# A change to a kernel

A Trainium2 kernel in raw Bass. Each change is traced through the code before it is run; then its result is given, and at the end why.

## The inputs

The reference program's inputs, by name, type and shape:

~~~text
x: float32 [4, 512, 128]
ctx_1024: float32 [4, 32, 128]
L0_xattn_wq: float32 [128, 128]
L0_xattn_bq: float32 [128]
L0_xattn_wk: float32 [128, 128]
L0_xattn_bk: float32 [128]
L0_xattn_wv: float32 [128, 128]
L0_xattn_bv: float32 [128]
L0_xattn_wo: float32 [128, 128]
L0_xattn_bo: float32 [128]
L0_ffn_Wr: float32 [128, 8]
L0_ffn_br: float32 [8]
L0_ffn_W_up: float32 [4, 128, 341]
L0_ffn_b_up: float32 [4, 341]
L0_ffn_W_down: float32 [8, 341, 128]
L0_ffn_b_down: float32 [8, 128]
L1_xattn_Wq: float32 [128, 128]
L1_xattn_Wkv: float32 [256, 128]
L1_xattn_Wout: float32 [128, 128]
L1_ffn_W1: float32 [8, 512, 128]
L1_ffn_b1: float32 [8, 512]
L1_ffn_W2: float32 [8, 128, 512]
L1_ffn_b2: float32 [8, 128]
~~~

## The kernel

This version passes the check below. Parts that the changes do not touch are left out, as marked.

~~~python
from contextlib import ExitStack
import numpy as np
import concourse.bass as bass
from concourse import mybir
B, SEQ, D = 4, 512, 128
KV = 32
P = 128
N_TOK = B * SEQ
TILES = N_TOK // P
TPB = SEQ // P
HEADS = (16, 8)
EXPERTS, GROUPS = 8, 4
CAP = N_TOK // EXPERTS
HALVES = CAP // P
# ... lines 15 to 26 left out
ROW = D + EXPERTS
SLOT_B = 16
BELOW = (SLOT_B - 1) / 2
ROUND = 1.5 * 2.0 ** 27
EPS = 1e-5
WARM0 = 6, 4
KEEP_RAMP = 8
Y_BUFFERS = 3
SPARSE = EXPERTS - 2
DENSE_GROUP = SPARSE // 2
# ... lines 37 to 43 stand in the diff
I16, I32, U32 = mybir.dt.int16, mybir.dt.int32, mybir.dt.uint32
ALU = mybir.AluOpType
ACT = mybir.ActivationFunctionType
X_AXIS = mybir.AxisListType.X
def columns(**widths):
    at, out = 0, {}
    for name, width in widths.items():
# ... lines 51 to 60 stand in the diff
    def __init__(self, engine, semaphore):
        self.engine, self.semaphore, self.count = engine, semaphore, 0
    def step(self, instruction):
        instruction.then_inc(self.semaphore, 1)
        self.count += 1
    def settle(self):
        self.engine.wait_ge(self.semaphore, self.count)
def build(nc, ins, out):
    with ExitStack() as ctx:
        def sb(name, shape, dt=F32):
            return ctx.enter_context(nc.sbuf_tensor(name, shape, dt))
        def sem(name):
            return ctx.enter_context(nc.semaphore(name))
        bank = [ctx.enter_context(nc.psum_tensor(f"bank{i}", [P, 512], F32)) for i in range(8)]
        TX = bank[0]
        ring = bank[1:4]
        score_bank = bank[4:6]
        ctx_bank, sum_bank = bank[6], bank[7]
# ... lines 79 to 82 left out
        dense_ring = bank[0], bank[1], bank[6], bank[7]
        dense_bank = (bank[3], bank[4], bank[0], bank[1]), (bank[7], bank[2], bank[0], bank[1])
        dispatch = nc.dram_tensor("dispatch_rows", [N_TOK, ROW], F32).ap()
        y = [nc.dram_tensor(f"y{i}", [N_TOK, D], F32).ap() for i in range(Y_BUFFERS)]
        c32 = sb("c32", [P, C32_W])
        csm = sb("csm", [P, CSM_W], F16)
        ident_bf = sb("ident_bf", [P, P], BF16)
        c16 = sb("c16", [P, C16_W], F16)
        kbits = sb("kbits", [P, STEPS * 8], I32)
        csum = sb("csum", [P, CSUM_W])
        def k32(name):
            return c32[:, C32[name][0]:C32[name][1]]
# ... lines 95 to 98 left out
        def k16(name):
            return c16[:, C16[name][0]:C16[name][1]]
# ... lines 101 to 103 left out
        rope = [sb(f"rope{a}", [P, 2, SEQ]) for a in range(2)]
# ... lines 105 to 135 left out
        q_ab = sb("q_ab", [P, 2, SEQ])
        q_a, q_b = q_ab[:, 0, :], q_ab[:, 1, :]
        q_t = [sb(f"q_t{i}", [P, SEQ]) for i in range(2)]
        q_tr = [sb(f"q_tr{i}", [P, SEQ], F32R) for i in range(2)]
        m_max = sb("m_max", [P, TPB, 16])
        m_hl = [sb(f"m_hl{i}", [P, TPB, 32], BF16) for i in range(2)]
        m_t = [sb(f"m_t{i}", [P, SEQ], BF16) for i in range(2)]
        probs_all = sb("probs", [P, 4, SEQ])
        probs = [probs_all[:, i, :] for i in range(4)]
        recip = sb("recip", [P, SEQ])
        recip_few = sb("recip_few", [P, P])
        att_t = [sb(f"att_t{i}", [P, SEQ]) for i in range(2)]
# ... lines 148 to 150 left out
        l_sum = sb("l_sum", [P, TILES])
        weight = sb("weight", [P, TILES, EXPERTS])
        cand = sb("cand", [P, EXPERTS, 8], I32)
        hit = [sb(f"hit{i}", [P, EXPERTS, 8]) for i in range(2)]
        above = sb("above", [P, CANDS, TILES, EXPERTS], BF16)
        picks = sb("picks", [P, 2, TILES + 1, EXPERTS], BF16)
# ... lines 157 to 163 stand in the diff
            "p (i k e) -> p i e k", i=2, e=EXPERTS)
        cand_hi = halves(cand[:, :, :], I16)[:, 0, :, :]
        hit_hi = [halves(hit[1][:, :, :], BF16)[:, i, :, :] for i in range(2)]
# ... lines 167 to 175 stand in the diff
        mid_last = (q_t[0], q_t[1], att_t[0], att_t[1])
        mid_one = sb("mid_one", [P, TILES, P])
        dense_gate = sb("dense_gate", [P, TILES, EXPERTS - SPARSE])
        def mid(b, f):
            if f == FT - 1:
                return mid_last[b][:, :]
# ... lines 182 to 186 left out
        y_back = (xn[:, :, :], probs_all[:, :, :].rearrange("p a n -> p (a n)").rearrange("p (t d) -> p t d", d=D))
# ... lines 188 to 191 left out
        expert_out = xn_t[:, :, :].rearrange("p (e h) d -> p e h d", h=HALVES)
        zero = sb("zero", [P, D])
        table_probe = sb("table_probe", [P, 8])
        load = {n: sem(f"load_{n}") for n in (
            "x0", "x1", "x2", "x3", "c32", "c32_first", "csm", "late", "kbits", "w_att0", "att1", "b_row",
# ... lines 197 to 206 left out
        class Attention:
            def __init__(self, a):
# ... lines 209 to 213 left out
                self.scale = float(D // self.heads) ** -0.5
# ... lines 215 to 240 left out
                self.out_psum = sem(f"out_psum_{a}")
                self.resid_done = sem(f"resid_done_{a}")
        att = [Attention(0), Attention(1)]
        bo_added = sem("bo_added")
        ident_ready = sem("ident_ready")
        router_psum, logit_ready, l_exp_ready = sem("router_psum"), sem("logit_ready"), sem("l_exp_ready")
# ... lines 247 to 253 stand in the diff
        gathered = [sem(f"gathered{i}") for i in range(SPARSE)]
        dense_up_psum, dense_mid, mid_ones = sem("dense_up_psum"), sem("dense_mid"), sem("mid_ones")
        dense_psum, dense_added = sem("dense_psum"), sem("dense_added")
        rows_psum, rows_t_ready = sem("rows_psum"), sem("rows_t_ready")
        up_psum, hidden_ready = sem("up_psum"), sem("hidden_ready")
        down_psum, expert_ready = sem("down_psum"), sem("expert_ready")
# ... lines 260 to 271 left out
        def counted_parts(s):
            cut = TILES // 2 if s < UPPER_STEPS else FIRST_WIDE
            return slice(0, cut), slice(cut, TILES)
        def tok(ap):
            return ap.rearrange("(p t) d -> p t d", t=TILES)
        def wait_tokens_early(engine, n, b, j=TPB - 1):
# ... lines 278 to 282 left out
        def wait_tokens_late(engine, n, b, j=TPB - 1):
# ... lines 284 to 289 left out
        def _(sp):
            def get(dst, src, name):
                sp.dma_start(dst, src).then_inc(load[name], 16)
# ... lines 293 to 298 left out
            get(c32[:, FIRST_W:C32_W], ins["c32"][:, FIRST_W:C32_W], "c32")
# ... lines 300 to 302 left out
            get(b_row[:, :], ins["b_row"][None, :].to_broadcast([P, D]), "b_row")
# ... lines 304 to 311 left out
            get(b2b[:, :, :], ins["b2"][None, :, :].to_broadcast([P, GEMMS, D]), "late")
            get(c16[:, :], ins["c16"], "late")
# ... lines 314 to 317 left out
            for i in range(Y_BUFFERS):
                sp.dma_start(tok(y[i]), zero[:, None, :].to_broadcast([P, TILES, D])).then_inc(y_init, 16)
            for b in range(B):
                span = slice(TPB * b, TPB * (b + 1))
                wait_tokens_late(sp, 1, b)
                sp.dma_start(tok(dispatch)[:, span, 0:D], xn[:, span, :]).then_inc(dispatched[0], 16)
            sp.wait_ge(weight_ready, 1)
            sp.dma_start(tok(dispatch)[:, :, D:ROW], weight[:, :, :]).then_inc(dispatched[1], 16)
            def wait_added(i):
                sp.wait_ge(added[i], 16 * HALVES * Y_OF.count(i))
            wait_added(0)
            sp.dma_start(y_back[0], tok(y[0])).then_inc(y_whole, 16)
            sp.wait_ge(expert_ready, HALVES * SPARSE)
# ... lines 331 to 335 left out
            sp.wait_ge(up_psum, SPARSE)
# ... lines 337 to 347 left out
        def pe_transpose_context(pe, L):
            pe.wait_ge(load["ctx"], 16)
            pe.wait_ge(load["c32_first"], 16)
            nc.tensor.transpose(score_bank[0][:, 0:P], ctx_rows[:, :], k32("ident")).then_inc(L.ctx_psum, 1)
        def pe_project_keys(pe, L):
            W = w_att[L.a]
            pe.wait_ge(load["w_att0" if L.a == 0 else "att1"], 16 * (1 + L.a))
# ... lines 355 to 363 left out
                    last = nc.tensor.matmul(L.v_bank[:, b * P:(b + 1) * P], k32("ones"), k32("bv"),
                                            start=False, stop=True)
            last.then_inc(L.v_psum, 1)
        def dve_rotate_keys(dve, chain, L):
# ... lines 368 to 371 left out
            dve.wait_ge(load["rope0" if L.a == 0 else "att1"], 32)
# ... lines 373 to 381 left out
        def dve_first_keys(dve, L):
            dve.wait_ge(load["c32_first"], 16)
            dve.wait_ge(L.k_rot_ready, 1)
            spread_keys(nc.vector, L, 0).then_inc(L.k_bd_dve, 1)
        def dve_values(dve, L):
            dve.wait_ge(load["c32"], 16)
# ... lines 388 to 390 left out
            nc.vector.tensor_tensor(v_bd[:, :, :], vp, mask, ALU.mult).then_inc(L.v_bd_ready, 1)
# ... lines 392 to 402 left out
                last = nc.tensor.transpose(dst[:, j * P:(j + 1) * P], xn[:, TPB * b + j, :], k32("ident"))
# ... lines 404 to 426 left out
        def pe_max_scores(pe, L, b, i):
            width = L.heads * KV
            per = 512 // width
            dst = pe_fill(pe, L, use_max(L, b) + i)
# ... lines 431 to 461 left out
        def pe_spread(pe, L, b):
            dst = last_sum if b == B - 1 else sum_bank
# ... lines 464 to 468 left out
        def act_spread(act, L, b):
# ... lines 470 to 472 left out
            nc.scalar.activation(recip[:, :], (last_sum if b == B - 1 else sum_bank)[:, :],
                                 ACT.Copy).then_inc(L.spread_ready, 1)
        def pe_values(pe, L, b):
# ... lines 476 to 478 left out
            for summing in (False, True):
                if summing:
                    dst = last_sum if last_batch else sum_bank
                    if 1 <= b < B - 1:
                        pe.wait_ge(L.resid_done, b)
                else:
                    dst = last_ctx if last_batch else ctx_bank
                    if 1 <= b < B - 1:
                        pe.wait_ge(L.att_ready, b)
                if summing:
                    pe.wait_ge(load["csum"], 16)
# ... lines 490 to 511 left out
                nc.tensor.matmul(dst[:, :], ksm("ones"), ksm("neg0"), start=True, stop=True)
        def pe_attention(pe, L, n, aside, ramp=None):
# ... lines 514 to 534 left out
            pe.wait_ge(load["csm"], 16)
# ... lines 536 to 589 left out
        def act_tokens(act, n, b, src):
            act.wait_ge(xn_psum[n], b + 1)
            nc.scalar.activation(xn_t[:, TPB * b:TPB * (b + 1), :].rearrange("p j t -> p (j t)"), src[:, :],
                                 ACT.Copy).then_inc(xn_t_ready[n], 1)
        def act_attention(act, L, n, ramp=None):
            def tokens(b):
                act_tokens(act, n, b, sum_bank if b == 1 else TX)
            def rounded_q(b):
                act.wait_ge(L.q_ready, b + 1)
                nc.scalar.activation(q_tr[b % 2][:, :], q_t[b % 2][:, :], ACT.Copy).then_inc(L.qr_ready, 1)
# ... lines 600 to 612 left out
            for b in range(B):
                rows_m = 2 * L.heads
                act.wait_ge(L.m_psum, b + 1)
                nc.scalar.activation(m_t[b % 2][0:rows_m, :], TX[:, :].bitcast(BF16)[0:rows_m, 0:SEQ],
                                     ACT.Copy).then_inc(L.m_t_ready, 1)
# ... lines 618 to 621 left out
                for g in range(L.hg):
# ... lines 623 to 626 left out
                    nc.scalar.activation(probs[v % 4][:, :], score_bank[v % 2][:, :], ACT.Exp,
                                         scale=L.scale).then_inc(L.probs_ready, 1)
# ... lines 629 to 643 left out
        def dve_attention(dve, chain, L, n, resid, early):
            cos, sin = rope[L.a][:, 0, :], rope[L.a][:, 1, :]
            def query(b):
# ... lines 647 to 649 left out
                for i, (dst, table) in enumerate(((q_a, cos), (q_b, sin))):
# ... lines 651 to 655 left out
                    if L.a == 0:
                        nc.vector.scalar_tensor_tensor(dst[:, :], src[:, :], b_col[:, i:i + 1], table,
                                                       ALU.add, ALU.mult).then_inc(read, 1)
                    else:
                        nc.vector.tensor_tensor(dst[:, :], src[:, :], table, ALU.mult).then_inc(read, 1)
# ... lines 661 to 680 left out
            def scale(b):
                dve.wait_ge(L.spread_ready, b + 1)
                nc.vector.tensor_tensor(att_t[b % 2][:, :], (last_ctx if b == B - 1 else ctx_bank)[:, :], recip[:, :],
                                        ALU.mult).then_inc(L.att_ready, 1)
# ... lines 685 to 726 left out
        def act_rough(act, n, b):
# ... lines 728 to 731 left out
            nc.scalar.activation(rstd[:, span], ln_s[:, span], ACT.Exp, scale=-0.5).then_inc(rough_ready, 1)
        def dve_refine(dve, chain, n, b, batches=1):
# ... lines 734 to 742 left out
            chain.step(nc.vector.scalar_tensor_tensor(r, a, 1.5, r, ALU.add, ALU.mult))
            chain.settle()
        def dve_normalise(x, n, t):
            nc.vector.tensor_scalar(xn[:, t, :], x[:, t, :], moments[:, t, 0:1], rstd[:, t:t + 1],
                                    ALU.subtract, ALU.mult).then_inc(xn_dve[n], 1)
        def pool_refine(pool, chain, n, b):
            ops = nc.gpsimd
            span = slice(TPB * b, TPB * (b + 1))
            r, a, v = rstd[:, span], ln_a[:, span], ln_v[:, span]
            pool.wait_ge(moments_ready[n], b + 1)
            chain.step(ops.tensor_scalar(v, moments[:, span, 1], EPS, -0.5, ALU.add, ALU.mult))
            pool.wait_ge(rough_ready, rough_count(n, b))
            chain.step(ops.tensor_tensor(a, r, r, ALU.mult))
            chain.settle()
            chain.step(ops.tensor_tensor(a, a, v, ALU.mult))
            chain.settle()
            chain.step(ops.tensor_scalar(a, a, 1.5, None, ALU.add))
            chain.settle()
            chain.step(ops.tensor_tensor(r, r, a, ALU.mult))
            chain.settle()
        def pool_centre(x, span):
            return nc.gpsimd.tensor_tensor(xn[:, span, :], x[:, span, :],
                                           moments[:, span, 0:1].to_broadcast([P, TPB, D]), ALU.subtract)
        def pool_normalise(pool, chain, x, n, b):
# ... lines 767 to 769 left out
            span = slice(TPB * b, TPB * (b + 1))
            chain.step(pool_centre(x, span))
            chain.settle()
            nc.gpsimd.tensor_tensor(xn[:, span, :], xn[:, span, :], rstd[:, span][:, :, None].to_broadcast([P, TPB, D]),
                                    ALU.mult).then_inc(xn_pool[n], 1)
        @block.gpsimd
        def _(pool):
# ... lines 777 to 782 left out
            for i in range(2):
                chain.settle()
                chain.step(P_.memset(hidden[i][BIAS_ROW:P, FT - 1, :], 1.0))
            chain.settle()
# ... lines 787 to 794 left out
            pool.wait_ge(load["c32_first"], 16)
# ... lines 796 to 801 left out
            pool.wait_ge(load["b_row"], 16)
            for b in range(B):
                P_.tensor_tensor(x_add[:, TPB * b:TPB * (b + 1), :], x_in[:, TPB * b:TPB * (b + 1), :],
                                 b_row[:, None, :].to_broadcast([P, TPB, D]), ALU.add).then_inc(bo_added, 1)
# ... lines 806 to 811 left out
            pool.wait_ge(att[1].k_bd_pool, 1 + B)
            for b in range(B):
                if b >= 1:
                    pool.wait_ge(mid_ones, b)
                P_.memset(mid(b, FT - 1)[BIAS_ROW:P, :], 1.0).then_inc(mid_ones, 1)
            def gather(e):
# ... lines 818 to 828 stand in the diff
                earlier = Y_OF[:e].count(Y_OF[e])
                first = earlier == 0
                if first:
                    pool.wait_ge(y_init, 16 * Y_BUFFERS)
                else:
                    pool.wait_ge(added[Y_OF[e]], 16 * HALVES * earlier)
                for h in range(HALVES):
                    c = h * EXPERTS + e
                    P_.indirect_dma_start(
                        y[Y_OF[e]],
                        bass.IndirectOffsetOnAxis(ap=slot_token[:, c:c + 1].bitcast(U32), axis=0),
                        expert_out[:, e, h, :], None,
                        compute_op=ALU.bypass if first else ALU.add).then_inc(added[Y_OF[e]], 16)
            pool.wait_ge(mid_ones, B)
            for e in range(SPARSE):
                gather(e)
            for e in range(SPARSE):
                add(e)
            pool.wait_ge(xn_dve[2], 2 * TPB)
            for b in range(2, B):
                span = slice(TPB * b, TPB * (b + 1))
# ... lines 850 to 853 left out
            def add_bias(b):
                P_.tensor_tensor(x_add[:, TPB * b:TPB * (b + 1), :].rearrange("p (g t) d -> p g t d", t=TPG),
                                 x_mid[:, TPB * b:TPB * (b + 1), :].rearrange("p (g t) d -> p g t d", t=TPG),
                                 c21[:, 2 * b:2 * b + 2, :][:, :, None, :].to_broadcast([P, 2, TPG, D]),
                                 ALU.add).then_inc(x3c_ready, 1)
            def final(b):
                span = slice(TPB * b, TPB * (b + 1))
# ... lines 861 to 864 left out
            for half in range(2):
                chain.step(P_.tensor_tensor(c21[:, 4 * half:4 * half + 4, :], c21[:, 4 * half:4 * half + 4, :],
                                            b2b[:, 4 * half:4 * half + 4, :], ALU.add))
            chain.settle()
# ... lines 869 to 873 left out
            pool_centre(x_mid, slice(TPB * (B - 2), TPB * (B - 1))).then_inc(xn_pool[3], 1)
# ... lines 875 to 880 left out
        def _(act):
            def get(dst, src, name):
                act.dma_start(dst, src).then_inc(load[name], 16)
# ... lines 884 to 887 left out
            get(c32[:, 0:FIRST_W], ins["c32"][:, 0:FIRST_W], "c32_first")
# ... lines 889 to 895 left out
            nc.scalar.activation(
                ctx_t[:, :, :, :],
                score_bank[0][:, 0:P].rearrange("p (b k) -> p b k", b=B)[:, :, None, :].to_broadcast([P, B, 4, KV]),
                ACT.Copy).then_inc(att[0].ctx_t_ready, 1)
            act_tokens(act, 0, 0, TX)
            act_rough(act, 0, 1)
            nc.scalar.activation(ident_bf[:, :], k32("ident"), ACT.Copy).then_inc(ident_ready, 1)
            act_attention(act, att[0], 0)
            def combined(g):
                act.wait_ge(w21_psum, g + 1)
                nc.scalar.activation(w21[:, g, :], w21_bank[g % 2][:, 0:D], ACT.Copy).then_inc(w21_ready, 1)
# ... lines 907 to 913 left out
            load_table(ACT.Silu)
            act.wait_ge(att[0].out_psum, B)
            for u in range(DENSE_UPS):
                b, f = u // FT, u % FT
                n = P if f < FT - 1 else F_LAST
# ... lines 919 to 932 stand in the diff
                    act.wait_ge(up_psum, e - 1)
                nc.scalar.activation(rows_t[e % 2][:, :], bank[e % 2][:, 0:CAP], ACT.Copy).then_inc(rows_t_ready, 1)
            copy_rows(0)
            for e in range(SPARSE):
                if e + 1 < SPARSE:
# ... lines 938 to 941 left out
                pair = bank[2 + 2 * (e % 2)], bank[3 + 2 * (e % 2)]
# ... lines 943 to 948 left out
            for g in range(GEMMS):
                half = g // 4
                nc.scalar.activation(c_one[half][:, g % 4, :], bank[4][:, half * D:(half + 1) * D], ACT.Copy,
                                     scale=k32("crow")[:, g:g + 1]).then_inc(c_one_ready, 1)
            combined(WHILE_LN)
            act_rough(act, 2, 0)
            def ramp(step):
                if step == 0:
                    act.wait_ge(w21_psum, GEMMS)
                    nc.scalar.activation(w21[:, WHILE_LN + 1:GEMMS, :].rearrange("p g d -> p (g d)"), bank[5][:, :],
                                         ACT.Copy).then_inc(w21_ready, 1)
                else:
                    half = step - 1
                    act.wait_ge(cb_psum, half + 1)
                    nc.scalar.activation(c21[:, 4 * half:4 * half + 4, :].rearrange("p g d -> p (g d)"),
                                         (ring[2], ctx_bank)[half][:, :], ACT.Copy).then_inc(c21_copied, 1)
            act_attention(act, att[1], 2, ramp)
            for b in range(2):
                act.wait_ge(fin_psum, b + 1)
                nc.scalar.activation(xn[:, TPB * b:TPB * (b + 1), :].rearrange("p j d -> p (j d)"), fin_bank[b][:, :],
                                     ACT.Copy).then_inc(fin_copied, 1)
# ... lines 970 to 974 left out
        def _(dve):
            chain = Chain(dve, dve_step)
            V = nc.vector
            dve.wait_ge(load["x0"], 16)
# ... lines 979 to 982 left out
            dve.wait_ge(load["x1"], 16)
            dve_moments(chain, 0, x_in, 1)
            dve_rotate_keys(dve, chain, att[0])
            def early0(step):
# ... lines 987 to 990 left out
                else:
                    dve.wait_ge(load[f"x{step}"], 16)
# ... lines 993 to 998 left out
            lp = bank[5][:, 0:TILES * EXPERTS].rearrange("p (t e) -> p t e", t=TILES)
            chain.step(V.tensor_reduce(l_max[:, :], lp, X_AXIS, ALU.max))
            chain.settle()
            V.tensor_tensor(logit[:, :, :], lp, l_max[:, :, None].to_broadcast([P, TILES, EXPERTS]),
                            ALU.subtract).then_inc(logit_ready, 1)
            dve.wait_ge(l_exp_ready, 1)
            chain.step(V.tensor_reduce(l_sum[:, :], l_exp[:, :, :], X_AXIS, ALU.add))
            chain.settle()
            chain.step(V.reciprocal(l_sum[:, :], l_sum[:, :]))
            chain.settle()
            V.tensor_tensor(weight[:, :, :], l_exp[:, :, :], l_sum[:, :, None].to_broadcast([P, TILES, EXPERTS]),
                            ALU.mult).then_inc(weight_ready, 1)
            dve.wait_ge(weight_ready, 1)
            dve.wait_ge(load["kbits"], 16)
            chain.step(V.tensor_copy(weight_hi[:, :, :], weight[:, :, :].bitcast(BF16)[:, :, 1:2 * EXPERTS:2]))
            between = {1: lambda: dve_values(dve, att[1])}
            for s in range(STEPS):
# ... lines 1016 to 1020 left out
                step_bits = (kbits[:, s * 8:(s + 1) * 8].bitcast(I16)[:, 1:16:2] if upper else
                             kbits[:, s * 8:(s + 1) * 8])[:, :, None].to_broadcast([P, 8, EXPERTS])
                tried_k = tried.rearrange("p e k -> p k e")
                if s == 0:
                    chain.step(V.tensor_copy(tried_k, step_bits))
                    chain.step(V.memset(base, 0.0))
                else:
                    chain.step(V.tensor_tensor(tried_k, base.bitcast(bits_type).rearrange("p e o -> p o e")
                                               .to_broadcast([P, 8, EXPERTS]), step_bits, ALU.bitwise_or))
                chain.settle()
                cf = tried_k[:, 1:8, :].bitcast(value_type)
                for part in counted_parts(s):
                    n = part.stop - part.start
                    V.tensor_tensor(above[:, :, part, :],
                                    tokens[:, None, part, :].to_broadcast([P, CANDS, n, EXPERTS]),
                                    cf[:, :, None, :].to_broadcast([P, CANDS, n, EXPERTS]),
# ... lines 1037 to 1040 left out
                cnt = bank[2][:, 0:CANDS * EXPERTS].rearrange("p (k e) -> p k e", k=CANDS)
                chain.step(V.scalar_tensor_tensor(found[s % 2].rearrange("p e k -> p k e")[:, 1:8, :], cnt, float(CAP), cf,
                                                  ALU.is_ge, ALU.mult))
                chain.settle()
                chain.step(V.tensor_reduce(after[(s + 1) % 2][:, :, 0:1], found[s % 2][:, :, :], X_AXIS, ALU.max))
                chain.settle()
            limit = hit_w[STEPS % 2][:, :, 0:1].rearrange("p e o -> p o e").to_broadcast([P, TILES, EXPERTS])
            V.tensor_tensor(picks[:, 0, 0:TILES, :], weight[:, :, :], limit, ALU.is_gt).then_inc(picks_ready, 1)
            V.tensor_tensor(picks[:, 1, 0:TILES, :], weight[:, :, :], limit, ALU.is_equal).then_inc(picks_ready, 1)
            dve.wait_ge(picks_ready, 2)
            chain.step(V.tensor_scalar(pos_far[:, :, :, :], picks[:, :, 0:TILES, :], -4096.0, 4096.0 - BELOW, ALU.mult, ALU.add))
            chain.settle()
            dve.wait_ge(prefix_ready, 1)
            pre = bank[5][:, 0:2 * (TILES + 1) * EXPERTS].rearrange("p (k t e) -> p k t e", k=2, t=TILES + 1)
            chain.step(V.tensor_tensor(pos_k[:, :, :, :], pre[:, :, 0:TILES, :], pos_far[:, :, :, :], ALU.add))
            chain.settle()
            chain.step(V.tensor_tensor(pos_k[:, 1, :, :], pos_k[:, 1, :, :],
                                       pre[:, 0, TILES:TILES + 1, :].to_broadcast([P, TILES, EXPERTS]), ALU.add))
            chain.settle()
            chain.step(V.tensor_tensor(pos_a[:, :, :], pos_k[:, 0, :, :], pos_k[:, 1, :, :], ALU.min))
            chain.settle()
            chain.step(V.tensor_scalar(pos_h[:, 0, :, :], pos_a[:, :, :], ROUND, ROUND, ALU.add, ALU.subtract))
# ... lines 1063 to 1090 stand in the diff
                    t = TPB * b + j
                    V.scalar_tensor_tensor(x_in[:, t, :], dense_bank[i][b][:, j * D:(j + 1) * D], dense_gate[:, t, i:i + 1],
                                           base[:, t, :], ALU.mult, ALU.add).then_inc(dense_added, 1)
            def scale_rows(e):
# ... lines 1095 to 1101 stand in the diff
            chain.settle()
            for b in range(B):
                dense_sum(0, b, x_mid)
            dve.wait_ge(dense_added, TILES)
            dense_sum(1, 0, x_in)
            for e in range(SPARSE - 1):
                scale_rows(e)
            dense_sum(1, 1, x_in)
            scale_rows(SPARSE - 1)
# ... lines 1111 to 1113 left out
            add_back(0, y_whole, slice(0, TILES))
            chain.settle()
            for i in range(2):
                add_back(1, y_half[i], slice(TILES // 2 * i, TILES // 2 * (i + 1)))
            chain.settle()
            def sum_up(b):
                span = slice(TPB * b, TPB * (b + 1))
                dve.wait_ge(y_loaded[b], 16)
                V.tensor_tensor(x_in[:, span, :], x_in[:, span, :], y_last(b), ALU.add).then_inc(x2_ready, 1)
# ... lines 1123 to 1139 left out
            for t in range(TILES - TPB, TILES):
                V.tensor_scalar(xn[:, t, :], x_mid[:, t, :], moments[:, t, 0:1], None,
                                ALU.subtract).then_inc(xn_dve[3], 1)
            dve_refine(dve, chain, 3, B - 2, 2)
            for b in (B - 2, B - 1):
                dve.wait_ge(x3c_ready, b + 1)
                dve.wait_ge(fin_psum, b + 1)
                for j in range(TPB):
# ... lines 1148 to 1151 left out
                    V.scalar_tensor_tensor(xn[:, t, :], src[:, j * D:(j + 1) * D], rstd[:, t:t + 1],
                                           x_add[:, t, :], ALU.mult, ALU.add).then_inc(fin_ready, 1)
        @block.tensor
        def _(pe):
# ... lines 1156 to 1162 left out
            def combined(g):
                if g == 0:
                    pe.wait_ge(load["ffn1"], 48)
# ... lines 1166 to 1168 left out
                if g <= WHILE_LN:
                    dst = w21_bank[g % 2][:, 0:D]
                else:
                    dst = bank[5][:, (g - WHILE_LN - 1) * D:(g - WHILE_LN) * D]
                for k in range(OT):
                    last = nc.tensor.matmul(dst, w1[:, g, k, :], w2t[:, g, k, :], start=(k == 0), stop=(k == OT - 1))
# ... lines 1175 to 1178 left out
            def dense_up(u):
                b, f = u // FT, u % FT
                if u == 0:
                    pe.wait_ge(load["experts"], 48)
                if u >= 4:
                    pe.wait_ge(dense_mid, u - 3)
# ... lines 1185 to 1187 left out
            def dense_down(i, t):
                b, j = t // TPB, t % TPB
                pe.wait_ge(dense_mid, FT * (b + 1))
                if i == 0 and t == 0:
                    pe.wait_ge(mid_ones, B)
                    pe.wait_ge(att[1].v_bd_ready, 1)
                for f in range(FT):
                    last = nc.tensor.matmul(dense_bank[i][b][:, j * D:(j + 1) * D], mid(b, f)[:, j * P:(j + 1) * P],
                                            w_down[:, SPARSE + i, f, :], start=(f == 0), stop=(f == FT - 1))
                if j == TPB - 1:
                    last.then_inc(dense_psum, 1)
            def dense_down_batch(i, b):
                for t in range(TPB * b, TPB * (b + 1)):
                    dense_down(i, t)
            def route(b):
                pe.wait_ge(xn_t_ready[1], b + 1)
                for t in range(TPB * b, TPB * (b + 1)):
                    last = nc.tensor.matmul(bank[5][:, t * EXPERTS:(t + 1) * EXPERTS], xn_t[:, t, :], wr[:, 0:EXPERTS],
                                            start=False, stop=True, skip_group_check=True)
                return last
            pe.wait_ge(load["router"], 32)
            nc.tensor.matmul(bank[5][:, 0:TILES * EXPERTS], k32("ones"), br[:, :], start=True, stop=True,
# ... lines 1210 to 1219 left out
            def bias_rows(half):
                for k in range(OT):
                    for q in range(4):
                        g = 4 * half + q
                        last = nc.tensor.matmul(bank[4][32 * q:32 * q + 32, half * D:(half + 1) * D], b1c[:, k, :],
# ... lines 1225 to 1227 left out
            def bias_everywhere(half):
                pe.wait_ge(c_one_ready, 4 * (half + 1))
                nc.tensor.matmul((ring[2], ctx_bank)[half][:, :], k32("ones"),
                                 c_one[half].rearrange("p g d -> p (g d)"),
                                 start=True, stop=True).then_inc(cb_psum, 1)
            for s in range(STEPS):
                for t in range(TILES):
                    for i, part in enumerate(counted_parts(s)):
                        if t == part.start:
                            pe.wait_ge(above_ready, 2 * s + 1 + i)
                    last = nc.tensor.matmul(bank[2][:, 0:CANDS * EXPERTS], ksm("ones"), above[:, :, t, :],
# ... lines 1239 to 1241 left out
                if STEPS - TPB <= s:
                    dense_down(0, s - (STEPS - TPB))
            pe.wait_ge(picks_ready, 2)
            pre = bank[5][:, 0:2 * (TILES + 1) * EXPERTS].rearrange("p (k t e) -> p k t e", k=2, t=TILES + 1)
            nc.tensor.matmul(pre, ksm("tri"), picks[:, :, :, :], start=True, stop=True)
            for t in range(TILES):
                last = nc.tensor.matmul(pre[:, :, t + 1:TILES + 1, :], ksm("ones"),
                                        picks[:, :, t:t + 1, :].to_broadcast([P, 2, TILES - t, EXPERTS]),
                                        start=False, stop=True, skip_group_check=True)
            last.then_inc(prefix_ready, 1)
# ... lines 1252 to 1281 stand in the diff
                pe.wait_ge(rows_t_ready, e + 1)
                if e >= 2:
                    pe.wait_ge(hidden_ready, FT * (e - 1))
                else:
                    pe.wait_ge(dense_added, TPB * (1 + e))
                pair = bank[2 + 2 * (e % 2)], bank[3 + 2 * (e % 2)]
# ... lines 1288 to 1291 left out
            def down(e):
                if e >= 2:
                    pe.wait_ge(expert_ready, HALVES * (e - 1))
                pe.wait_ge(hidden_ready, FT * (e + 1))
                for h in range(HALVES):
                    for f in range(FT):
                        last = nc.tensor.matmul(bank[6 + e % 2][:, h * D:(h + 1) * D], hidden[e % 2][:, f, h * P:(h + 1) * P],
# ... lines 1299 to 1303 left out
            for e in range(SPARSE):
                if e + 1 < SPARSE:
                    up(e + 1)
                if e + 2 < SPARSE:
# ... lines 1308 to 1310 left out
                if e == SPARSE - 1:
# ... lines 1312 to 1315 left out
            for half in range(2):
                bias_rows(half)
            for g in range(WHILE_LN, GEMMS):
                combined(g)
            def ramp():
                pe.wait_ge(w21_ready, WHILE_LN + 1)
                for half in range(2):
                    bias_everywhere(half)
                pe.wait_ge(w21_ready, WHILE_LN + 2)
                pe.wait_ge(c21_copied, 1)
            def combined_ffn(b):
# ... lines 1327 to 1329 left out
                for j in range(TPB):
                    t = TPB * b + j
                    dst = last_sum if b == B - 1 and j >= TPB // 2 else fin_bank[b]
                    last = nc.tensor.matmul(dst[:, j * D:(j + 1) * D], xn_t[:, t, :], w21[:, t // TPG, :],
# ... lines 1334 to 1342 left out
def _rope_table(heads, interleaved):
# ... lines 1344 to 1346 left out
    e = np.arange(D) % hd
    if interleaved:
        freq = np.exp(-np.arange(dim, dtype=f4) * f4(np.log(f4(10000.0))) / f4(dim)).astype(f4)
        which, sign = e // 2, np.where(e % 2, 1.0, -1.0)
    else:
        freq = (f4(1.0) / np.power(f4(10000.0), np.arange(0, hd, 2, dtype=f4) / f4(hd))).astype(f4)
        which, sign = e % dim, np.where(e < dim, -1.0, 1.0)
    ang = (np.arange(SEQ, dtype=f4)[None, :] * freq[which][:, None]).astype(f4)
    return np.stack([np.cos(ang), np.sin(ang) * sign[:, None]], axis=1).astype(f4)
def _swap(heads, interleaved):
    hd = D // heads
    c = np.arange(D)
    return c ^ 1 if interleaved else np.where(c % hd < hd // 2, c + hd // 2, c - hd // 2)
def _constants():
    p = np.arange(P)
    ke = np.arange(P)
    hd = [D // h for h in HEADS]
    c32 = np.zeros((P, C32_W), np.float32)
    def put(dst, table, name, value):
        dst[:, table[name][0]:table[name][1]] = value
    put(c32, C32, "ident", np.eye(P))
    for a in range(2):
# ... lines 1369 to 1375 stand in the diff
    csum = np.zeros((P, CSUM_W), np.float32)
    for a in range(2):
        h = HEADS[a]
        m = np.arange(32 * h // 4)
        put(csum, CSUM, f"sum{a}", (m % 32)[None, :] % h == 4 * (m // 32)[None, :] + p[:, None] // KV)
        c, e = np.arange(4 * P) // P, np.arange(4 * P) % P
        put(csum, CSUM, f"spread{a}", (p[:, None] // 32 == c[None, :]) & (p[:, None] % 32 == e[None, :] // hd[a]))
    csm = np.zeros((P, CSM_W), np.float16)
    put(csm, CSM, "tri", p[:, None] < ke[None, :])
    put(csm, CSM, "ones", 1.0)
    for a in range(2):
        h = HEADS[a]
# ... lines 1388 to 1399 stand in the diff
    kbits = np.ascontiguousarray(np.broadcast_to(bits, (P, STEPS * 8)))
    return c32, csum, csm, c16, kbits
def kernel(**inputs):
    import concourse.bacc as bacc
    from concourse.bass_utils import run_bass_kernel_spmd
    g = {k: np.asarray(v) for k, v in inputs.items()}
    c32, csum, csm, c16, kbits = _constants()
    c32[0, C32["bv"][0]:C32["bv"][1]] = g["L0_xattn_bv"]
    sw = [_swap(HEADS[0], True), _swap(HEADS[1], False)]
    def stack(ws):
        return np.ascontiguousarray(np.stack(ws, axis=1))
# ... lines 1411 to 1414 left out
    w_up = np.pad(g["L0_ffn_W_up"], ((0, 0), (0, 0), (0, pad_f))).reshape(GROUPS, D, FT, P).transpose(1, 0, 2, 3)
    b_up = np.pad(g["L0_ffn_b_up"], ((0, 0), (0, pad_f))).reshape(GROUPS, FT, P).transpose(2, 0, 1)
    w_down = np.pad(g["L0_ffn_W_down"], ((0, 0), (0, pad_f), (0, 0))).reshape(EXPERTS, FT, P, D).transpose(2, 0, 1, 3).copy()
    w_down[BIAS_ROW, :, FT - 1, :] = g["L0_ffn_b_down"]
    arrays = {
        "x": g["x"].reshape(TILES, P, D).transpose(1, 0, 2), "ctx": g["ctx_1024"].reshape(B * KV, D),
        "c32": c32, "csum": csum, "csm": csm, "c16": c16, "kbits": kbits,
# ... lines 1422 to 1427 left out
        "br": np.pad(np.tile(g["L0_ffn_br"], TILES).reshape(1, TILES * EXPERTS), ((0, P - 1), (0, 0))),
        "w_up": w_up, "b_up": b_up, "w_down": w_down,
        "w1": g["L1_ffn_W1"].reshape(GEMMS, OT, P, D).transpose(2, 0, 1, 3),
        "w2t": g["L1_ffn_W2"].transpose(0, 2, 1).reshape(GEMMS, OT, P, D).transpose(2, 0, 1, 3),
        "b1c": np.repeat(g["L1_ffn_b1"].reshape(GEMMS, OT, P).transpose(2, 1, 0), 1, axis=2),
        "b2": g["L1_ffn_b2"],
    }
    b1 = np.zeros((P, OT, 32), np.float32)
# ... lines 1436 to 1446 left out
    return np.ascontiguousarray(r.results[0]["out"].transpose(1, 0, 2)).reshape(B, SEQ, D)
~~~

## The check

Each version is built for the chip and then run in the instruction-level simulator with its race detector on. The run must end, and the outputs must be finite and agree with the reference within bounds. A version can fail by a data race, a semaphore race, a deadlock, NaN or inf, wrong values, a read of memory that it has not written, or a refusal by the build. The simulator fills memory that was never written with NaN and refuses most reads of bytes that still belong to an earlier tile.

## Change 1, to the kernel above

~~~diff
--- before.py
+++ after.py
@@ -37,7 +37,10 @@
 Y_OF = (0, 1, 2, 0, 1, 2)
 DENSE_UPS = B * FT
 WHILE_LN = 3
-DENSE_EARLY = 10
+DENSE_EARLY = 7
+PARTS = 2
+PER = SPARSE // PARTS
+PART_ROWS = SLOT_B * PER
 LN_EXP = "natural_log_exp_and_others"
 F32, F32R = mybir.dt.float32, mybir.dt.float32r
 BF16, F16 = mybir.dt.bfloat16, mybir.dt.float16
@@ -51,10 +54,10 @@
         out[name] = (at, at + width)
         at += width
     return out, at
-C32, C32_W = columns(ident=P, head0=16, head1=8, four0=4, four1=4, bv=P, ones=P, vmask0=P, vmask1=P, expert=P, crow=8)
+C32, C32_W = columns(ident=P, head0=16, head1=8, four0=4, four1=4, bv=P, ones=P, vmask0=P, vmask1=P, expert=PART_ROWS, crow=8)
 CSUM, CSUM_W = columns(sum0=P, sum1=2 * 32, spread0=4 * P, spread1=4 * P)
 CSM, CSM_W = columns(tri=P, ones=P, neg0=4 * P, neg1=2 * P)
-C16, C16_W = columns(iota_a=P, iota_b=P, token=TILES * P, place=8 * P)
+C16, C16_W = columns(iota_a=PART_ROWS, iota_b=PART_ROWS, token=TILES * PART_ROWS, place=8 * P)
 FIRST_W = C32["vmask0"][0]
 W_Q, W_QS, W_K, W_KS, W_V, W_O = range(6)
 class Chain:
@@ -157,7 +160,6 @@
         pos_a = sb("pos_a", [P, TILES, EXPERTS])
         pos_k = sb("pos_k", [P, 2, TILES, EXPERTS])
         pos_far = sb("pos_far", [P, 2, TILES, EXPERTS])
-        token_number = sb("token_number", [P, TILES])
         pos_h = sb("pos_h", [P, 2, TILES, EXPERTS], F16)
         weight_hi = pos_h[:, 0, :, :].bitcast(BF16)
         halves = lambda words, dt: words.rearrange("p e k -> p (e k)").bitcast(dt).rearrange(
@@ -167,9 +169,12 @@
         by_candidate = lambda words: words.rearrange("p e k -> p (e k)").rearrange("p (k e) -> p e k", e=EXPERTS)
         cand_w = by_candidate(cand[:, :, :])
         hit_w = [by_candidate(hit[i][:, :, :]) for i in range(2)]
-        onehot_a, onehot_b = (probs_all[:, 2 * i:2 * i + 2, :].rearrange("p a n -> p (a n)").bitcast(F16)
-                              .rearrange("p (t a e) -> p t a e", t=TILES, a=16) for i in range(2))
-        ids = sb("ids", [P, P], F16)
+        words = TILES * PART_ROWS // 2
+        onehot_at = [(0, words), (TPB * SEQ - 2 * words, TPB * SEQ - words)]
+        onehot_a, onehot_b = ([probs_all[:, :, :].rearrange("p a n -> p (a n)")[:, onehot_at[part][i]:onehot_at[part][i] + words]
+                               .bitcast(F16).rearrange("p (t a e) -> p t a e", t=TILES, a=SLOT_B) for part in range(PARTS)]
+                              for i in range(2))
+        ids = sb("ids", [PART_ROWS, PARTS, PART_ROWS], F16)
         slot_token = sb("slot_token", [P, HALVES * EXPERTS], I32)
         rows = (probs_all[:, :, :].rearrange("p a n -> p (a n)")[:, 0:SPARSE * HALVES * ROW]
                 .rearrange("p (c r) -> p c r", r=ROW))
@@ -247,7 +252,7 @@
         weight_ready = sem("weight_ready")
         above_ready, counted = sem("above_ready"), sem("counted")
         picks_ready, prefix_ready = sem("picks_ready"), sem("prefix_ready")
-        numbered, onehot_ready = sem("numbered"), sem("onehot_ready")
+        onehot_ready = sem("onehot_ready")
         ids_place_psum, ids_slots_ready = sem("ids_place_psum"), sem("ids_slots_ready")
         dispatched = [sem(f"dispatched{i}") for i in range(2)]
         y_init = sem("y_init")
@@ -818,11 +823,12 @@
                 if e == 0:
                     pool.wait_ge(dispatched[0], 16 * B)
                     pool.wait_ge(dispatched[1], 16)
-                    pool.wait_ge(ids_slots_ready, 2)
+                if e % PER == 0:
+                    pool.wait_ge(ids_slots_ready, 2 * (e // PER) + 2)
                 for h in range(HALVES):
                     c = h * EXPERTS + e
                     P_.indirect_dma_start(
-                        rows[:, h * SPARSE + e, :], None, dispatch,
+                        rows[:, e * HALVES + h, :], None, dispatch,
                         bass.IndirectOffsetOnAxis(ap=slot_token[:, c:c + 1].bitcast(U32), axis=0)).then_inc(gathered[e], 16)
             def add(e):
                 pool.wait_ge(expert_ready, HALVES * (e + 1))
@@ -919,14 +925,6 @@
                 act.wait_ge(dense_up_psum, u + 1)
                 nc.scalar.activation(mid(b, f)[0:n, :], dense_ring[u % 4][0:n, :], ACT.Silu,
                                      bias=b_up[0:n, DENSE_GROUP, f:f + 1]).then_inc(dense_mid, 1)
-            act.wait_ge(load["late"], 32)
-            nc.scalar.activation(token_number[:, :], k16("token").rearrange("p (t n) -> p t n", t=TILES)[:, :, 0],
-                                 ACT.Copy).then_inc(numbered, 1)
-            act.wait_ge(numbered, 1)
-            act.wait_ge(onehot_ready, 1)
-            for t in range(TILES // 2):
-                nc.scalar.activation(onehot_b[:, t, :, :], onehot_b[:, t, :, :], ACT.Copy,
-                                     scale=token_number[:, t:t + 1]).then_inc(numbered, 1)
             def copy_rows(e):
                 act.wait_ge(rows_psum, e + 1)
                 if e >= 2:
@@ -1063,28 +1061,39 @@
             chain.settle()
             chain.step(V.tensor_tensor(pos_h[:, 1, :, :], pos_a[:, :, :], pos_h[:, 0, :, :], ALU.subtract))
             chain.settle()
+            dve.wait_ge(load["late"], 32)
+            digits = [k16(name).rearrange("p (a e) -> p a e", e=PER)[:, None, :, :].to_broadcast([P, TILES, SLOT_B, PER])
+                      for name in ("iota_a", "iota_b")]
+            token = k16("token").rearrange("p (t a e) -> p t a e", t=TILES, a=SLOT_B)
+            def onehot(dst, i, part):
+                return V.tensor_tensor(dst[part],
+                                       pos_h[:, i, :, PER * part:PER * (part + 1)][:, :, None, :]
+                                       .to_broadcast([P, TILES, SLOT_B, PER]), digits[i], ALU.is_equal)
+            def numbers(part):
+                V.tensor_tensor(onehot_b[part], onehot_b[part], token, ALU.mult).then_inc(onehot_ready, 1)
+            def own(part):
+                dve.wait_ge(ids_place_psum, 2 * part + 1)
+                V.tensor_tensor(ids[:, part, :], bank[6 - part][0:PART_ROWS, 0:PART_ROWS], k32("expert")[0:PART_ROWS, :],
+                                ALU.mult).then_inc(ids_slots_ready, 1)
+            def slots(part):
+                dve.wait_ge(ids_place_psum, 2 * part + 2)
+                V.tensor_copy(slot_token[:, :].rearrange("p (h e) -> p h e", h=HALVES)[:, :, PER * part:PER * (part + 1)],
+                              bank[7 - 5 * part][:, 0:HALVES * PER].rearrange("p (h e) -> p h e", h=HALVES)
+                              ).then_inc(ids_slots_ready, 1)
+            chain.step(onehot(onehot_b, 1, 0))
+            chain.settle()
+            numbers(0)
+            onehot(onehot_a, 0, 0).then_inc(onehot_ready, 1)
+            chain.step(onehot(onehot_b, 1, 1))
+            own(0)
+            chain.settle()
+            numbers(1)
+            slots(0)
+            onehot(onehot_a, 0, 1).then_inc(onehot_ready, 1)
             chain.step(V.scalar_tensor_tensor(dense_gate[:, :, :], pos_a[:, :, SPARSE:], float(CAP) - BELOW - 0.5,
                                               weight[:, :, SPARSE:], ALU.is_lt, ALU.mult))
-            dve.wait_ge(load["late"], 32)
-            digits = [k16(name).rearrange("p (a e) -> p a e", e=EXPERTS)[:, None, :, :].to_broadcast([P, TILES // 2, 16, EXPERTS])
-                      for name in ("iota_a", "iota_b")]
-            token = k16("token").rearrange("p (t a e) -> p t a e", t=TILES, a=16)
-            def onehot(dst, i, half):
-                return V.tensor_tensor(dst[:, half, :, :],
-                                       pos_h[:, i, half, :][:, :, None, :].to_broadcast([P, TILES // 2, 16, EXPERTS]),
-                                       digits[i], ALU.is_equal)
-            first, second = slice(0, TILES // 2), slice(TILES // 2, TILES)
-            onehot(onehot_b, 1, first).then_inc(onehot_ready, 1)
-            onehot(onehot_a, 0, first).then_inc(onehot_ready, 1)
-            chain.step(onehot(onehot_b, 1, second))
-            chain.settle()
-            V.tensor_tensor(onehot_b[:, second, :, :], onehot_b[:, second, :, :], token[:, second, :, :],
-                            ALU.mult).then_inc(onehot_ready, 1)
-            onehot(onehot_a, 0, second).then_inc(onehot_ready, 1)
-            dve.wait_ge(ids_place_psum, 1)
-            V.tensor_tensor(ids[:, :], bank[6][:, 0:P], k32("expert"), ALU.mult).then_inc(ids_slots_ready, 1)
-            dve.wait_ge(ids_place_psum, 2)
-            V.tensor_copy(slot_token[:, :], bank[7][:, 0:HALVES * EXPERTS]).then_inc(ids_slots_ready, 1)
+            own(1)
+            slots(1)
             def dense_sum(i, b, base):
                 dve.wait_ge(dense_psum, B * i + b + 1)
                 for j in range(TPB):
@@ -1095,7 +1104,7 @@
                 dve.wait_ge(down_psum, e + 1)
                 for h in range(HALVES):
                     V.tensor_scalar(expert_out[:, e, h, :], bank[6 + e % 2][:, h * D:(h + 1) * D],
-                                    rows[:, h * SPARSE + e, D + e:D + e + 1], None, ALU.mult).then_inc(expert_ready, 1)
+                                    rows[:, e * HALVES + h, D + e:D + e + 1], None, ALU.mult).then_inc(expert_ready, 1)
             def add_back(i, ready, span):
                 dve.wait_ge(ready, 16)
                 chain.step(V.tensor_tensor(x_in[:, span, :], x_in[:, span, :], y_back[i][:, span, :], ALU.add))
@@ -1252,30 +1261,37 @@
             dense_up(DENSE_UPS - 1)
             for t in range(TPB, DENSE_EARLY):
                 dense_down(0, t)
-            for t in range(TILES):
-                if t % 8 == 0:
-                    pe.wait_ge(onehot_ready, 2 if t == 0 else 4)
-                    pe.wait_ge(numbered, 1 + TILES // 2)
-                last = nc.tensor.matmul(bank[6][:, 0:P], onehot_b[:, t, :, :], onehot_a[:, t, :, :],
-                                        start=(t == 0), stop=(t == TILES - 1))
-            last.then_inc(ids_place_psum, 1)
-            pe.wait_ge(ids_slots_ready, 1)
-            by_a = ids[:, :].rearrange("p (h l e) -> p l h e", h=HALVES, l=8)
-            for l in range(8):
-                last = nc.tensor.matmul(bank[7][:, 0:HALVES * EXPERTS].rearrange("p (h e) -> p h e", h=HALVES),
-                                        k16("place")[:, l * P:(l + 1) * P], by_a[:, l, :, :],
-                                        start=(l == 0), stop=(l == 7))
-            last.then_inc(ids_place_psum, 1)
-            for t in range(DENSE_EARLY, TILES):
+            def slots_of(part):
+                pe.wait_ge(onehot_ready, 2 * part + 2)
+                if part == 0:
+                    pe.wait_ge(dense_mid, DENSE_UPS)
+                for t in range(TILES):
+                    last = nc.tensor.matmul(bank[6 - part][0:PART_ROWS, 0:PART_ROWS], onehot_b[part][:, t, :, :],
+                                            onehot_a[part][:, t, :, :], start=(t == 0), stop=(t == TILES - 1))
+                last.then_inc(ids_place_psum, 1)
+            def place(part):
+                pe.wait_ge(ids_slots_ready, 2 * part + 1)
+                by_a = ids[:, part, :].rearrange("p (h l e) -> p l h e", h=HALVES, l=8)
+                dst = bank[7 - 5 * part][:, 0:HALVES * PER].rearrange("p (h e) -> p h e", h=HALVES)
+                for l in range(8):
+                    last = nc.tensor.matmul(dst, k16("place")[0:PART_ROWS, l * P:(l + 1) * P], by_a[:, l, :, :],
+                                            start=(l == 0), stop=(l == 7))
+                last.then_inc(ids_place_psum, 1)
+            slots_of(0)
+            place(0)
+            dense_down(0, DENSE_EARLY)
+            slots_of(1)
+            place(1)
+            for t in range(DENSE_EARLY + 1, TILES):
                 dense_down(0, t)
-            pe.wait_ge(ids_slots_ready, 2)
+            pe.wait_ge(ids_slots_ready, 2 * PARTS)
             dense_down_batch(1, 0)
             def transpose_rows(e):
                 pe.wait_ge(gathered[e], 16 * HALVES)
                 if e < 2:
                     pe.wait_ge(dense_added, TPB * (3 + e))
                 for h in range(HALVES):
-                    last = nc.tensor.transpose(bank[e % 2][:, h * P:(h + 1) * P], rows[:, h * SPARSE + e, 0:D],
+                    last = nc.tensor.transpose(bank[e % 2][:, h * P:(h + 1) * P], rows[:, e * HALVES + h, 0:D],
                                                k32("ident"))
                 last.then_inc(rows_psum, 1)
             def up(e):
@@ -1369,7 +1385,7 @@
         put(c32, C32, f"head{a}", p[:, None] // hd[a] == np.arange(HEADS[a])[None, :])
         put(c32, C32, f"four{a}", (p[:, None] // hd[a]) % 4 == np.arange(4)[None, :])
         put(c32, C32, f"vmask{a}", (ke[None, :] // hd[a]) % 4 == p[:, None] // KV)
-    put(c32, C32, "expert", p[:, None] % EXPERTS == ke[None, :] % EXPERTS)
+    put(c32, C32, "expert", p[:, None] % PER == np.arange(PART_ROWS)[None, :] % PER)
     gemm = np.arange(GEMMS)
     put(c32, C32, "crow", p[:, None] == (32 * (gemm % 4) + gemm)[None, :])
     put(c32, C32, "ones", 1.0)
@@ -1388,12 +1404,12 @@
         col = np.arange(h * KV)
         put(csm, CSM, f"neg{a}", -1.0 * ((p[:, None] < 2 * h) & (p[:, None] % h == col[None, :] // KV)))
     c16 = np.zeros((P, C16_W), np.float16)
-    put(c16, C16, "iota_a", np.repeat(SLOT_B * np.arange(16), EXPERTS)[None, :])
-    put(c16, C16, "iota_b", np.repeat(np.arange(16) - BELOW, EXPERTS)[None, :])
-    put(c16, C16, "token", (np.arange(TILES)[None, :, None] + TILES * p[:, None, None] + np.zeros((1, 1, P))).reshape(P, -1))
+    put(c16, C16, "iota_a", np.repeat(SLOT_B * np.arange(SLOT_B), PER)[None, :])
+    put(c16, C16, "iota_b", np.repeat(np.arange(SLOT_B) - BELOW, PER)[None, :])
+    put(c16, C16, "token", (np.arange(TILES)[None, :, None] + TILES * p[:, None, None] + np.zeros((1, 1, PART_ROWS))).reshape(P, -1))
     place = np.zeros((P, 8, P))
     for l in range(8):
-        place[:, l, :] = ke[None, :] == 16 * l + p[:, None] // EXPERTS
+        place[:, l, :] = ke[None, :] == 16 * l + p[:, None] // PER
     put(c16, C16, "place", place.reshape(P, -1))
     shifts = BITS * (STEPS - 1 - np.arange(STEPS))
     bits = (np.arange(8)[None, :] << shifts[:, None]).reshape(1, -1).astype(np.int32)
~~~

### Trace

1. The diff, hunk by hunk.
- Constants: `DENSE_EARLY` 10 to 7; `PARTS`=2, `PER`=3, `PART_ROWS`=48; `expert`, `iota_a`, `iota_b` and `token` narrow.
- Buffers: `token_number` goes; `onehot_a/b` become two lists inside `probs_all`; `ids` becomes [48, 2, 48] F16.
- Semaphore `numbered` goes.
- Pool gather: waits 2 and 4 on `ids_slots_ready`; `rows` slab becomes `e * HALVES + h`.
- ACT: the token scaling and its waits go.
- DVE: one-hots, `own` and `slots` run per part, using banks 6/7 then 5/2; `dense_gate` moves later.
- `scale_rows` and `transpose_rows` take the new slab index.
- PE: `slots_of`/`place` per part, `dense_down(0, 7)` between them, final wait 4.
- Host constants are rebuilt for period 3.

2. Layout of `probs_all`, 2048 words. `words` = 16*48/2 = 384. Part 0: a at 0..384, b at 384..768. Part 1: a at 1280..1664, b at 1664..2048. Each slice is 768 F16 values = 16*16*3, so the rearrange fits. `rows` has ROW = 136 words per slab: experts 0-2 fill 0..816, experts 3-5 fill 816..1632. Experts 0-2 touch only part 0's one-hots; experts 3-5 touch only part 1's a.

3. Can gather(0) overwrite one-hots still in use? It waits for `ids_slots_ready` 2. The second increment is `slots(0)`, which waits `ids_place_psum` 2 from `place(0)`, behind `slots_of(0)`. The Trainium skill's TensorE page says that matmuls complete in program order, so the reads are over. The DVE writes of part 0 were themselves awaited through `onehot_ready` 2. Meanwhile DVE works at 1280 and up. gather(3) waits 4, i.e. `slots(1)`, after `slots_of(1)`. Both overlaps are ordered.

4. Semaphore counts. `onehot_ready`: numbers(0)=1, a[0]=2, numbers(1)=3, a[1]=4; PE waits 2 and 4. `ids_place_psum`: slots_of(0)=1, place(0)=2, slots_of(1)=3, place(1)=4; DVE waits 1, 2, 3, 4. `ids_slots_ready`: own(0)=1, slots(0)=2, own(1)=3, slots(1)=4; PE waits 1, 3 and finally 4. Each semaphore has one incrementing engine, in FIFO order, so no wait can be met by another increment.

5. Cycle? DVE does b[0], numbers(0), a[0], b[1], then `own(0)` needs slots_of(0). PE needs `onehot_ready` 2 (given) and `dense_mid` DENSE_UPS. ACT's dense loop depends on `dense_up_psum`, and all ups are issued before this point. `place(0)` needs own(0); DVE's slots(0) needs place(0). PE then does t=7 and waits for 4, supplied by numbers(1) and a[1], which follow slots(0). own(1), place(1), slots(1) chain likewise. PE's `ids_slots_ready` 4 precedes `dense_down_batch(1, 0)`, and DVE reaches `dense_sum` only after slots(1). No cycle forms.

6. Same-engine read-after-write on DVE. numbers(0) reads b[0] after `chain.step`/`chain.settle`. b[1] is stepped, own(0) intervenes, then `chain.settle()` precedes numbers(1). `pos_h[:, 1]` is settled before all of this. `dense_gate` is now stepped after the last of those settles: is it awaited before `dense_sum` reads it? The old code had a settle after onehot_b's second half. In the new code the outer-level `chain.settle()` just before `for b in range(B): dense_sum(0, b, x_mid)` waits for the whole count, including this step. Closed there.

7. PSUM banks. Bank 6 and bank 7 belong to `dense_ring`; ACT reads them for the Silus. The removed `numbered` wait used to order this; `pe.wait_ge(dense_mid, DENSE_UPS)` in slots_of(0) now does, for both banks. Bank 5 held `pre`: DVE's reads of it precede `onehot_ready` 4 on the same engine. Bank 2 held `cnt`, whose last DVE read is also earlier. Prior users of bank 5, such as the logits, had to finish before the prefix matmul wrote it with `start=True`.

8. Later writers of those banks. `dense_bank[1][0]` = bank 7 and `dense_bank[1][1]` = bank 2 come after PE's wait for 4, hence after both `slots` reads. up(1) uses banks 4 and 5, later still than own(1)'s read. While DVE reads bank 7 in slots(0), PE writes bank 4 (t=7) and bank 5; while DVE reads bank 2 in slots(1), PE writes banks 0 and 1. No bank is shared at once.

9. Dense tiles: t=0..3 in the last search steps, 4..6 from `range(TPB, 7)`, then 7, then 8..15. All sixteen run once, and `dense_psum` still rises in batch order, with batch 1's increment at t=7. Batch 2 in bank 0 now starts after all `dense_mid`, stricter than before.

10. Values. slots_of gives row b*3+e, column a*3+e'; the mask `p % 3 == col % 3` keeps e=e'. `by_a` splits a as h*8+l. `place[p, l, ke]` is ke == 16l + p//3, and rows 0..47 give p//3 = 0..15. Output partition is 16l+b for half h, so position h*128+16l+b = 16a+b. Rows 48 and above of `place` would match wrong slots, but `[0:PART_ROWS]` excludes them. Token numbers up to 2047 are exact in F16, and only one term is nonzero.

11. Is `token` right? It is t + 16p repeated 48 times, viewed (t a e): correct. `iota_a` is 16*a and `iota_b` is b-7.5, each repeated 3 times, matching `(a e)`. The copy into `slot_token` writes columns h*8+3*part+0..2; gather and add read h*8+e for e<6. Columns 6, 7, 14, 15 stay unwritten and the printed uses never read them.

12. While Pool reads `slot_token` column 8 for gather(0), DVE may write columns 3-5 and 11-13. These are disjoint bytes, though strided around each other. The passing code has unordered interleaved writes of `dispatch` (0:D and D:ROW), so there disjoint strided accesses alone do not count as a conflict.

13. Operands. The matmul takes K=128, M=48, output at partition 0; place takes K=48, both operands starting at partition 0. `own` has one PSUM and one SBUF input. F16 pairs match. Broadcast patterns have three free dims as before. c16 shrinks from 3328 to 1888 columns and `token_number` disappears, so space falls.

14. Removed ACT waits: `late`, `numbered`, `onehot_ready`. ACT next waits `rows_psum`, which follows PE's wait on DVE and the gathers, so `crow` in c32 is still loaded by then (DVE waited on `load["c32"]`). PE reads `place` after DVE's `late` wait, via `ids_slots_ready`. `expert` is read after `load["c32"]` in dve_values. FIRST_W is unchanged because vmask0 precedes the narrowed field.

15. Weighing: no fault found. The riskiest access is gather(0) writing words 0..272 of `probs_all` while part 1 is still being worked; `pool.wait_ge(ids_slots_ready, 2 * (e // PER) + 2)` and the 1280 offset close it. Next is bank 6 after the Silus, closed by the `dense_mid` wait. The forecast is that the version passes.

Verdict before the run: it passes the check (chance of passing: 90 in 100).

### Result

The version passed the check. It also gave the right result on a Trainium2 chip.

## Why change 1 passed

A near version failed with a data race:

~~~text
RaceCondition: Single-core race (core 0)
WRITE(probs) without proper synchronization with prior op WRITE(probs) which is DVE instruction #210, but this WRITE is only synchronized with DVE instructions through #209. The current op is SDMA packets on SWDGE queue 0 (qPoolDynamic) engines 0,1,2,3,4,5,6,7,8,9,10,11,12,13,14,15 (#1 on engine 0).
Prior Instruction I-1098 : DVE TensorTensor out=[dt.float16@probs_set+1024:[[4096, 128], [1, 768]]] in=[dt.float16@pos_h_set+3:[[256, 128], [8, 16], [0, 16], [1, 3]], dt.float16@c16_set:[[1888, 128], [0, 16], [1, 48]]] op=AluOpType.is_equal  update:S[onehot_ready]++1
[cut]
~~~

From that version to this one:

~~~diff
--- before.py
+++ after.py
@@ -170,6 +170,8 @@
         cand_w = by_candidate(cand[:, :, :])
         hit_w = [by_candidate(hit[i][:, :, :]) for i in range(2)]
-        onehot_a, onehot_b = ([probs_all[:, 2 * i + part, :].bitcast(F16)[:, 0:TILES * PART_ROWS]
-                               .rearrange("p (t a e) -> p t a e", t=TILES, a=SLOT_B) for part in range(PARTS)]
+        words = TILES * PART_ROWS // 2
+        onehot_at = [(0, words), (TPB * SEQ - 2 * words, TPB * SEQ - words)]
+        onehot_a, onehot_b = ([probs_all[:, :, :].rearrange("p a n -> p (a n)")[:, onehot_at[part][i]:onehot_at[part][i] + words]
+                               .bitcast(F16).rearrange("p (t a e) -> p t a e", t=TILES, a=SLOT_B) for part in range(PARTS)]
                               for i in range(2))
         ids = sb("ids", [PART_ROWS, PARTS, PART_ROWS], F16)
@@ -827,5 +829,5 @@
                     c = h * EXPERTS + e
                     P_.indirect_dma_start(
-                        rows[:, h * SPARSE + e, :], None, dispatch,
+                        rows[:, e * HALVES + h, :], None, dispatch,
                         bass.IndirectOffsetOnAxis(ap=slot_token[:, c:c + 1].bitcast(U32), axis=0)).then_inc(gathered[e], 16)
             def add(e):
@@ -1103,5 +1105,5 @@
                 for h in range(HALVES):
                     V.tensor_scalar(expert_out[:, e, h, :], bank[6 + e % 2][:, h * D:(h + 1) * D],
-                                    rows[:, h * SPARSE + e, D + e:D + e + 1], None, ALU.mult).then_inc(expert_ready, 1)
+                                    rows[:, e * HALVES + h, D + e:D + e + 1], None, ALU.mult).then_inc(expert_ready, 1)
             def add_back(i, ready, span):
                 dve.wait_ge(ready, 16)
@@ -1290,5 +1292,5 @@
                     pe.wait_ge(dense_added, TPB * (3 + e))
                 for h in range(HALVES):
-                    last = nc.tensor.transpose(bank[e % 2][:, h * P:(h + 1) * P], rows[:, h * SPARSE + e, 0:D],
+                    last = nc.tensor.transpose(bank[e % 2][:, h * P:(h + 1) * P], rows[:, e * HALVES + h, 0:D],
                                                k32("ident"))
                 last.then_inc(rows_psum, 1)
~~~

The easiest place to break is the early gather. `pool.wait_ge(ids_slots_ready, 2 * (e // PER) + 2)` lets experts 0 to 2 go at value 2, the increment of `slots(0)`, while `onehot(onehot_a, 0, 1)` is still to come on DVE. Only placement keeps the two apart. With `rows[:, e * HALVES + h, :]` experts 0 to 2 fill slabs 0 to 5, words 0 to 816 of `probs`. `onehot_at` puts part 1 at 1280 to 2048. Experts 3 to 5 fill 816 to 1632 and reach `onehot_a[1]` only after value 4, which `slots(1)` gives once `slots_of(1)` has read it.

The near version had `probs_all[:, 2 * i + part, :]` and `h * SPARSE + e`. Its `onehot_a[1]` took words 512 to 896, which the message prints as `probs_set+1024` with 768 float16 elements. Its `pos_h_set+3` input and `onehot_ready` increment mark part 1. Expert 0's second gather went to slab 6, words 816 to 952, so 816 to 896 overlapped. The message puts this write one past what the gather's wait covers: DVE #210 against #209, likely `slots(0)`. That expert 0's second gather is the current op is likely; the message does not name the expert. The rule comes from the message: a DMA's write must be synchronized with an engine's prior write of the same bytes.

The trace in hindsight. The forecast was right. Steps 2 and 3 decided it: slabs end at 816 and 1632, part 1 starts at 1280, and the waits are 2 and 4. Two clauses are false, though neither changes the forecast. Step 5 says that `numbers(1)` follows `slots(0)`; in the code it comes before it, and only `onehot(onehot_a, 0, 1)` follows. Step 8 says that PE writes bank 5 while DVE reads bank 7 in `slots(0)`; `slots_of(1)` waits for `onehot_ready` 4, which comes only after `slots(0)` on DVE, so only bank 4 can be written then. Step 12 leaned on the passing code's interleaved `dispatch` writes to clear `slot_token`; the columns, 0 and 8 read against 3-5 and 11-13 written, are indeed disjoint, and the run reports no race there. The run also reports none for the dependence in step 6, where `dense_gate` relies on the outer `chain.settle()` before `dense_sum`. The correct chip result is one observation of the chip and does not prove every schedule.

To carry over. When a gather is released after the first part of a split computation, list the word ranges it writes and compare them with the scratch that the later part still has to write or read, under both the slab order and the buffer offsets.
